# A change to a kernel

A Trainium2 kernel in Tile for eight cores. Each change is traced through the code before it is run; then its result is given, and at the end why.

## The inputs

From the reference program:

~~~python
kernel_name = 'mk_adaln_d1_jaxref_r2_8eb56f'
_drawn_inputs = setup_float32
def setup_float32(seed: int=0):
    np.random.seed(seed)
    _w = jnp.asarray
    def _L0_attn_setup():
        import jax, jax.numpy as jnp
        import numpy as np
        DIM = 512
        EPS = 1e-12
        def _rmsnorm(x, gamma):
            norm = jnp.sqrt(jnp.sum(x * x, axis=-1, keepdims=True))
            scale = jnp.asarray(np.sqrt(x.shape[-1]), x.dtype)
            return x / jnp.maximum(norm, EPS) * scale * gamma
        key = jax.random.key(0)
        k1, k2, k3 = jax.random.split(key, 3)
        b, n, d = (2, 2048, DIM)
        x = jax.random.normal(k1, (b, n, d), dtype=jnp.float32)
        w_qkva = jax.random.normal(k2, (3 * d, d), dtype=jnp.float32) * (1.0 / np.sqrt(d))
        gamma = jnp.ones((d,), dtype=jnp.float32)
        return {'x': x, 'gamma': gamma, 'w_qkva': w_qkva}
    _L0_attn_in = _L0_attn_setup()
    def _L0_ffn_setup():
        import jax, jax.numpy as jnp
        import numpy as np
        K = 2
        CAP_FACTOR = 1.25
        key = jax.random.key(0)
        ks = jax.random.split(key, 6)
        B, T, C, H, E = (8, 1024, 512, 2048, 8)
        return {'x': jax.random.normal(ks[0], (B, T, C), dtype=jnp.float32), 'Wr': jax.random.normal(ks[1], (C, E), dtype=jnp.float32) * 0.02, 'W1': jax.random.normal(ks[2], (E, C, H), dtype=jnp.float32) * 0.02, 'b1': jax.random.normal(ks[3], (E, H), dtype=jnp.float32) * 0.02, 'W2': jax.random.normal(ks[4], (E, H, C), dtype=jnp.float32) * 0.02, 'b2': jax.random.normal(ks[5], (E, C), dtype=jnp.float32) * 0.02}
    _L0_ffn_in = _L0_ffn_setup()
    _L0_c = _w((lambda *s: np.random.randn(*s).astype(np.float32) * 0.05)(4, 512))
    _L0_wmod = _w((lambda *s: np.random.randn(*s).astype(np.float32) * 0.05)(512, 6 * 512) * 512 ** (-0.5))
    _d = {'L0_attn_x': _L0_attn_in['x'], 'L0_attn_gamma': _L0_attn_in['gamma'], 'L0_attn_w_qkva': _L0_attn_in['w_qkva'], 'L0_ffn_Wr': _L0_ffn_in['Wr'], 'L0_ffn_W1': _L0_ffn_in['W1'], 'L0_ffn_b1': _L0_ffn_in['b1'], 'L0_ffn_W2': _L0_ffn_in['W2'], 'L0_ffn_b2': _L0_ffn_in['b2'], 'L0_c': _L0_c, 'L0_wmod': _L0_wmod}
    _x0 = _d['L0_attn_x']
    _d['L0_attn_x'] = jax.random.normal(jax.random.fold_in(jax.random.key(0), 1), (4, 2048, 512), dtype=_x0.dtype)
    del _x0
    return _d
def setup_float32(seed=0):
    import zlib
    import numpy as np
    out = dict(_drawn_inputs(seed))
    spreads = {'L0_attn_gamma': (1.0, 0.2)}
    factors = {'L0_ffn_Wr': 4.154,
     'L0_ffn_W1': 4.39,
     'L0_ffn_b1': 8.0,
     'L0_ffn_W2': 3.63,
     'L0_ffn_b2': 26.619}
    for name, (base, spread) in spreads.items():
        noise = np.random.default_rng([zlib.crc32(name.encode()), seed]).standard_normal(out[name].shape)
        drawn = base * np.exp(spread * noise) if base else spread * noise
        out[name] = jnp.asarray(drawn.astype(out[name].dtype))
    for name, factor in factors.items():
        out[name] = (out[name] * factor).astype(out[name].dtype)
    return out
def setup_inputs():
    return {k: jnp.asarray(v).astype(jnp.bfloat16) for k, v in setup_float32(0).items()}
~~~

## The kernel

This version passes the check below.

~~~python
import numpy as np
import concourse.bass as bass
from concourse import mybir
from concourse.libnrt import PhysicalAddress, logical_to_physical_core_id
from concourse.replica_groups import get_dma_mask_from_physical
F32 = mybir.dt.float32
F16 = mybir.dt.float16
BF16 = mybir.dt.bfloat16
I32 = mybir.dt.int32
ACT = mybir.ActivationFunctionType
ALU = mybir.AluOpType
AX = mybir.AxisListType
NB, T, D, E, H, CAP = 4, 2048, 512, 8, 2048, 320
NC = 8
TL = T // NC
SP = 107
NS = 3 * SP
ALL = ("core_a", "core_b", "hbm")
def input_shard_spec():
    return {
        "L0_attn_x": (None, ALL, None),
        "L0_ffn_W1": (ALL, None, None),
        "L0_ffn_b1": (ALL, None),
        "L0_ffn_W2": (ALL, None, None),
        "L0_ffn_b2": (ALL, None),
    }
def _tables():
    p = np.arange(128)
    t = np.arange(TL)
    f16, f32 = np.float16, np.float32
    r = np.arange(8)
    h128 = np.zeros((128, 128 + 2 * TL), f16)
    h128[:, 0:128] = np.eye(128)
    for j in range(2):
        h128[:, 128 + j * TL : 128 + (j + 1) * TL] = 2 * p[:, None] + j <= t[None, :]
    f128 = np.zeros((128, 128 + 8 + 8 + 3), f32)
    f128[:, 0:128] = np.eye(128)
    f128[:, 128:136] = r * NS - 1.0
    f128[:, 136:144] = -1e-6 * r
    f128[:SP, 144:147] = 3 * np.arange(SP)[:, None] + np.arange(3)[None, :]
    f8 = np.broadcast_to((3 * np.arange(SP)[None, :] + np.arange(3)[:, None]).reshape(1, NS), (8, NS)).astype(f32).copy()
    h8 = np.zeros((8, 17), f16)
    h8[:, 0:8] = r[:, None] < r[None, :]
    h8[:, 8:16] = r[:, None] <= r[None, :]
    h8[:, 16] = 256.0 * r
    core = np.zeros((8, 128, 104), f32)
    for c in range(8):
        m = np.zeros((8, 8), f32)
        m[:, 0:4] = ((r > 0) & (r < c))[:, None]
        m[:, 4:8] = (r < c)[:, None]
        n = np.zeros((4, 8), f32)
        n[:] = (r > 0) & (r >= c)
        core[c, :, 0:64] = m.reshape(64)
        core[c, :, 64:96] = n.reshape(32)
        core[c, :, 96:104] = r < c
    return dict(h128=h128, f128=f128, f8=f8, h8=h8, core=core)
def kernel(tc, ins, outs):
    nc = tc.nc
    V, S, G, PE = nc.vector, nc.scalar, nc.gpsimd, nc.tensor
    out = outs[0]
    x_in, gamma, wqkva = ins["L0_attn_x"], ins["L0_attn_gamma"], ins["L0_attn_w_qkva"]
    wr_in, w1_in, b1_in = ins["L0_ffn_Wr"], ins["L0_ffn_W1"], ins["L0_ffn_b1"]
    w2_in, b2_in, c_in, wmod_in = ins["L0_ffn_W2"], ins["L0_ffn_b2"], ins["L0_c"], ins["L0_wmod"]
    tb = {k: nc.inline_tensor(v, name="tbl_" + k) for k, v in _tables().items()}
    Xd = [nc.dram_tensor(f"xd{b}", [8, 128, 1024], F16) for b in range(NB)]
    Yd = [nc.dram_tensor(f"yd{b}", [8, SP, 3 * D], BF16) for b in range(NB)]
    with (
        tc.sbuf_pool(name="const", bufs=1) as K,
        tc.sbuf_pool(name="work", bufs=2) as W,
        tc.psum_pool(name="psum", bufs=2) as P,
    ):
        ev = [K.tile([64, 128], F32, name=f"ev{b}") for b in range(NB)]
        incs = [K.tile([8, TL], F16, name=f"inc{b}") for b in range(NB)]
        tots = [K.tile([8, 8], F32, name=f"tots{b}") for b in range(NB)]
        Ob = [K.tile([128, 7, 1024], BF16, name=f"Ob{i}") for i in range(2)]
        shared = [z[:] for z in ev + incs + tots + Ob] + [z[:] for z in Xd + Yd]
        pid = nc.sync.partition_id()
        xt = [K.tile([128, 2, D], BF16, name=f"x{b}") for b in range(NB)]
        def load(name, shape, dt, src, eng=None, **kw):
            t_ = K.tile(shape, dt, name=name, **kw)
            (eng or nc.sync).dma_start(out=t_[:], in_=src)
            return t_
        def loadx(b):
            nc.sync.dma_start(out=xt[b][:], in_=x_in[b].rearrange("(p j) d -> p j d", j=2))
        wraw = K.tile([128, 12, D], BF16, name="wraw", tag="w2")
        wqv = wqkva.rearrange("(m p) d -> p m d", p=128)
        def loadw(g):
            nc.sync.dma_start(out=wraw[:, 4 * g : 4 * g + 4, :], in_=wqv[:, 4 * g : 4 * g + 4, :])
        loadx(0)
        crow = load("crow", [4, D], BF16, c_in[:, :], eng=nc.scalar)
        id16t = load("id16", [128, 128], F16, tb["h128"][:, 0:128], eng=nc.scalar)
        wmv = wmod_in.rearrange("(k p) n -> p k n", p=128)
        wma = K.tile([128, 4, 1024], BF16, name="wma", tag="h1")
        nc.sync.dma_start(out=wma[:], in_=wmv[:, :, 0:1024])
        loadw(2)
        gT0 = load("gT0", [128, 4], BF16, gamma.rearrange("(k p) -> p k", p=128))
        loadw(1)
        loadw(0)
        loadx(1)
        f128 = load("f128", [128, 147], F32, tb["f128"][:, :])
        wmb = K.tile([128, 4, 2048], BF16, name="wmb", tag="w1")
        nc.sync.dma_start(out=wmb[:], in_=wmv[:, :, 1024:3072])
        wr0 = load("wr0", [128, 4, 8], BF16, wr_in.rearrange("(k p) e -> p k e", p=128))
        coret = K.tile([128, 104], F32, name="coret")
        nc.sync.dma_start(out=coret[:], in_=tb["core"][bass.ds(pid, 1), :, :].rearrange("o p f -> (o p) f"))
        loadx(2)
        Ut = load("U", [128, 2 * TL], F16, tb["h128"][:, 128:])
        f8 = load("f8", [8, NS], F32, tb["f8"][:, :])
        h8 = load("h8", [8, 17], F16, tb["h8"][:, :])
        b1T0 = load("b1T0", [128, 16], BF16, b1_in[0].rearrange("(k p) -> p k", p=128))
        b2T0 = load("b2T0", [128, 4], BF16, b2_in[0].rearrange("(k p) -> p k", p=128))
        loadx(3)
        id16, U = id16t[:], Ut[:].rearrange("p (j t) -> p j t", j=2)
        ident, rowadd, tie, slotv = f128[:, 0:128], f128[:, 128:136], f128[:, 136:144], f128[0:SP, 144:147]
        cM = coret[:, 0:64].rearrange("p (r i) -> p r i", r=8)
        cN = coret[:, 64:96].rearrange("p (i r) -> p i r", i=4)
        cB = coret[:, 96:104]
        ones32 = K.tile([128, 128], F32, name="ones32")
        zeros = K.tile([128, TL], F32, name="zeros")
        mhalf = K.tile([128, 2], F32, name="mhalf")
        idb = K.tile([128, 128], BF16, name="idb")
        gT = K.tile([128, 4], F32, name="gT")
        G.memset(mhalf[:], -0.5)
        G.memset(ones32[:], 1.0)
        G.memset(zeros[:], 0.0)
        dz = K.tile([128, 512], BF16, name="dz", tag="dz")
        V.memset(dz[:], 0.0)
        scT = K.tile([128, 4, 4], F16, name="scT")
        scB = K.tile([128, 4, 4, 128], F16, name="scB")
        modT = K.tile([128, 24, 4], F32, name="modT")
        Abc = K.tile([128, NB, D], F16, name="Abc", tag="Abc")
        Sbc = K.tile([128, NB, D], F16, name="Sbc", tag="Sbc")
        wT = K.tile([128, 4, 3 * D], F16, name="wT")
        gaT = K.tile([128, 4, 4], F32, name="gaT")
        gbT = K.tile([128, 4, 4], F32, name="gbT")
        gbb = K.tile([128, 4, 4], F32, name="gbb")
        A2s = K.tile([128, 4, 4], F32, name="A2s")
        b1T = K.tile([128, 16], F32, name="b1T")
        b2T = K.tile([128, 4], F32, name="b2T")
        wrf = K.tile([128, 4, NB, 8], F32, name="wrf")
        wx = K.tile([128, 4, NB, 2, 8], F16, name="wx")
        wsum = K.tile([128, NB, 8], F32, name="wsum")
        cst = K.tile([128, NB, 8], F32, name="cst")
        x1 = [K.tile([128, 2, D], F16, name=f"x1_{b}") for b in range(NB)]
        st = [dict() for _ in range(NB)]
        def warm(n):
            pz = P.tile([128, 512], F32, name="pz", tag="mm", bufs=4)
            for _ in range(n):
                PE.matmul(pz[:], dz[:, 0:128], dz[:], start=True, stop=True)
        def silu_c():
            sig = K.tile([4, D], F32, name="sigc")
            S.activation(sig[:], crow[:], ACT.Sigmoid)
            V.tensor_copy(idb[:], id16)
            sc = K.tile([4, D], F16, name="sc")
            V.tensor_tensor(sc[:], crow[:], sig[:], ALU.mult)
            pt = P.tile([128, 4, 4], F16, name="tpc", tag="sm")
            for k in range(4):
                PE.transpose(pt[:, k, :], sc[:, k * 128 : (k + 1) * 128], id16[0:4, 0:4])
            V.tensor_copy(scT[:], pt[:])
            V.tensor_copy(scB[:], scT[:].unsqueeze(3).to_broadcast([128, 4, 4, 128]))
            V.tensor_copy(gT[:], gT0[:])
        def modbc(b):
            for n in range(2):
                pm = P.tile([128, D], F32, name="pmb", tag="mm", bufs=4)
                for k in range(4):
                    PE.matmul(pm[:], scB[:, k, b, :], wma[:, k, n * D : (n + 1) * D], start=k == 0, stop=k == 3)
                if n == 0:
                    S.copy(Sbc[:, b, :], pm[:])
                else:
                    S.activation(Abc[:, b, :], pm[:], ACT.Identity, bias=ones32[:, 0:1])
        def w_transposes(g):
            for h in range(2):
                pw = P.tile([128, 2, 4, 128], BF16, name="pw", tag="mm", bufs=4)
                for i in range(2):
                    k = 2 * h + i
                    for m in range(4):
                        PE.transpose(pw[:, i, m, :], wraw[:, 4 * g + m, k * 128 : (k + 1) * 128], idb[:])
                for i in range(2):
                    k = 2 * h + i
                    dst, src = wT[:, k, g * D : (g + 1) * D], pw[:, i].rearrange("p m c -> p (m c)")
                    if i or g == 0:
                        S.activation(dst, src, ACT.Copy, scale=gT[:, k : k + 1])
                    else:
                        V.tensor_scalar(dst, src, gT[:, k : k + 1], None, ALU.mult)
        def mod2():
            pm = P.tile([128, 16, 4], F32, name="pm", tag="sm")
            for m in range(16):
                for k in range(4):
                    PE.matmul(pm[:, m, :], wmb[:, k, m * 128 : (m + 1) * 128], scT[:, k, :], start=k == 0, stop=k == 3)
            S.copy(modT[:, 8:24, :], pm[:])
            yield
            sgn = W.tile([128, 4, 4], F32, name="sgn")
            V.tensor_scalar(sgn[:], modT[:, 8:12, :], 0.0, 2.0, ALU.is_ge, ALU.mult)
            mag = W.tile([128, 4, 4], F32, name="mag")
            V.scalar_tensor_tensor(mag[:], modT[:, 8:12, :], -1.0, modT[:, 8:12, :], ALU.mult, ALU.max)
            V.tensor_scalar(mag[:], mag[:], 0.25, None, ALU.max)
            V.scalar_tensor_tensor(gaT[:], sgn[:], -1.0, mag[:], ALU.add, ALU.mult)
            V.tensor_scalar(A2s[:], modT[:, 16:20, :], 1.0, None, ALU.add)
            bc = [128, 4, NB, 8]
            wrb = wr0[:].unsqueeze(2).to_broadcast(bc)
            V.tensor_tensor(wrf[:], wrb, A2s[:].unsqueeze(3).to_broadcast(bc), ALU.mult)
            V.tensor_copy(wx[:, :, :, 0, :], wrf[:])
            V.tensor_tensor(wx[:, :, :, 1, :], wrf[:], wx[:, :, :, 0, :], ALU.subtract)
            wsb = K.tile(bc, F32, name="wsb")
            G.tensor_tensor(wsb[:], wrb, modT[:, 12:16, :].unsqueeze(3).to_broadcast(bc), ALU.mult)
            sgb = W.tile([128, 4, 4], F32, name="sgb")
            G.tensor_scalar(sgb[:], modT[:, 20:24, :], 0.0, 2.0, ALU.is_ge, ALU.mult)
            G.tensor_scalar(sgb[:], sgb[:], -1.0, None, ALU.add)
            mgb = W.tile([128, 4, 4], F32, name="mgb")
            G.tensor_tensor(mgb[:], sgb[:], modT[:, 20:24, :], ALU.mult)
            G.tensor_scalar(mgb[:], mgb[:], 0.25, None, ALU.max)
            G.tensor_tensor(gbT[:], sgb[:], mgb[:], ALU.mult)
            G.tensor_copy(b1T[:], b1T0[:])
            G.tensor_copy(b2T[:], b2T0[:])
            G.tensor_tensor(gbb[:], gbT[:], b2T[:].unsqueeze(2).to_broadcast([128, 4, 4]), ALU.mult)
            yield
            pc = P.tile([128, 2, NB, 8], F32, name="pc", tag="sm")
            for n, src in enumerate((wrf, wsb)):
                for k in range(4):
                    PE.matmul(pc[:, n], ones32[:], src[:, k], start=k == 0, stop=k == 3)
            S.copy(wsum[:], pc[:, 0])
            V.tensor_tensor(cst[:], pc[:, 1], tie.unsqueeze(1).to_broadcast([128, NB, 8]), ALU.add)
        def gate(later, earlier):
            dep = mybir.DependencyInfo(mybir.DependencyClass.Sync, mybir.DependencyReason.DATA)
            tc.add_manual_dep(later.ins, earlier.ins.name, dep, reason="gate")
        def s1(b):
            src = xt[b]
            bs = W.tile([128, 2, 6], F32, name="bs")
            mv = W.tile([128, 2, 2], F32, name="mv")
            for j in range(2):
                V.bn_stats(bs[:, j, :], src[:, j, :])
            for j in range(2):
                V.bn_aggr(mv[:, j, :], bs[:, j, :])
            ve = W.tile([128, 2], F32, name="ve")
            V.tensor_scalar(ve[:], mv[:, :, 1], 1e-5, None, ALU.add)
            rs = W.tile([128, 2], F32, name="rs")
            G.tensor_tensor(rs[:], ve[:], mhalf[:], ALU.pow)
            yield
            nm = W.tile([128, 2], F32, name="nm")
            V.scalar_tensor_tensor(nm[:], mv[:, :, 0], -1.0, rs[:], ALU.mult, ALU.mult)
            h = W.tile([128, 2, D], F16, name="h")
            for j in range(2):
                if b:
                    S.activation(h[:, j, :], src[:, j, :], ACT.Identity, bias=nm[:, j : j + 1], scale=rs[:, j : j + 1])
                else:
                    V.tensor_scalar(h[:, j, :], src[:, j, :], rs[:, j : j + 1], nm[:, j : j + 1], ALU.mult, ALU.add)
            yield
            sq = W.tile([128, D], BF16, name="sq", bufs=1)
            n2 = W.tile([128, 2], F32, name="n2")
            for j in range(2):
                V.tensor_tensor(h[:, j, :], h[:, j, :], Abc[:, b, :], ALU.mult)
                V.tensor_tensor(h[:, j, :], h[:, j, :], Sbc[:, b, :], ALU.add)
                S.activation(sq[:], h[:, j, :], ACT.Square, accum_out=n2[:, j : j + 1])
            yield
            nx = W.tile([128, 2], F32, name="nx")
            V.tensor_scalar(nx[:], n2[:], 1e-24, None, ALU.max)
            rn = W.tile([128, 2], F32, name="rn")
            G.tensor_tensor(rn[:], nx[:], mhalf[:], ALU.pow)
            yield
            tp = P.tile([128, 4, 2, 128], F16, name="tp1", tag="tp")
            for j in range(2):
                V.tensor_scalar(h[:, j, :], h[:, j, :], rn[:, j : j + 1], float(np.sqrt(512.0)), ALU.mult, ALU.mult)
                for k in range(4):
                    PE.transpose(tp[:, k, j, :], h[:, j, k * 128 : (k + 1) * 128], id16)
            hn = W.tile([128, 4, TL], F16, name="hn")
            S.copy(hn[:].rearrange("q k (p j) -> q k j p", j=2), tp[:])
            st[b]["hn"] = hn
            yield
        def s1x(b):
            tp = P.tile([128, 4, 2, 128], BF16, name="tpx", tag="tp")
            for j in range(2):
                for k in range(4):
                    PE.transpose(tp[:, k, j, :], xt[b][:, j, k * 128 : (k + 1) * 128], idb[:])
            xT = W.tile([128, 4, 2, 128], BF16, name="xT")
            S.copy(xT[:], tp[:])
            st[b]["xT"] = xT
        def s2(b):
            hn = st[b]["hn"]
            a = W.tile([128, 4, TL], F32, name="a", bufs=1)
            loc = W.tile([128, 4, TL], F16, name="loc")
            pr = W.tile([128, 4, TL], F16, name="pr")
            q = W.tile([128, 4, TL], F16, name="q")
            def mm(dst, m):
                for k in range(4):
                    PE.matmul(dst, wT[:, k, m * 128 : (m + 1) * 128], hn[:, k, :], start=k == 0, stop=k == 3)
            for k in range(4):
                pm = P.tile([128, 2, TL], F32, name="pak", tag="mm", bufs=4)
                mm(pm[:, 0, :], 8 + k)
                mm(pm[:, 1, :], 4 + k)
                S.activation(a[:, k, :], pm[:, 0, :], ACT.Sigmoid)
                V.tensor_tensor_scan(loc[:, k, :], a[:, k, :], pm[:, 1, :], 0.0, ALU.mult, ALU.add)
                V.tensor_tensor_scan(pr[:, k, :], a[:, k, :], zeros[:], 1.0, ALU.mult, ALU.add)
                yield
            mk = W.tile([128, 8], F32, name="mk")
            V.tensor_copy(mk[:, 0:4], pr[:, :, TL - 1])
            V.tensor_copy(mk[:, 4:8], loc[:, :, TL - 1])
            pk = P.tile([8, 128], F32, name="pk", tag="sm")
            PE.transpose(pk[:], mk[:], ident)
            msg = W.tile([8, 128], F32, name="msg")
            V.tensor_copy(msg[:], pk[:])
            send(b, 0, ev[b][:], msg[:], repeat="R i c -> S (R i) c")
            yield
            for h in range(2):
                pm = P.tile([128, 2, TL], F32, name="pq", tag="mm", bufs=4)
                mm(pm[:, 0, :], 2 * h)
                mm(pm[:, 1, :], 2 * h + 1)
                for i in range(2):
                    k = 2 * h + i
                    S.activation(q[:, k, :], pm[:, i, :], ACT.Copy, scale=gaT[:, k, b : b + 1])
            yield
            ql = W.tile([128, 4, TL], F16, name="ql")
            qp = W.tile([128, 4, TL], F16, name="qp")
            V.tensor_tensor(ql[:], q[:], loc[:], ALU.mult)
            V.tensor_tensor(qp[:], q[:], pr[:], ALU.mult)
            st[b].update(ql=ql, qp=qp)
            yield
        def s3(b):
            ql, qp, xT = st[b]["ql"], st[b]["qp"], st[b]["xT"]
            qlj = ql[:].rearrange("c k (p j) -> c k j p", j=2)
            qpj = qp[:].rearrange("c k (p j) -> c k j p", j=2)
            pl = P.tile([128, 2, 16], F32, name="pl", tag="sm")
            px = []
            for j in range(2):
                p_ = P.tile([128, D], F32, name="px", tag="mm", bufs=4)
                px.append(p_)
                PE.matmul(p_[:], idb[:], xt[b][:, j, :], start=True, stop=False)
                for k in range(4):
                    PE.matmul(p_[:, k * 128 : (k + 1) * 128], qlj[:, k, j, :], id16, start=False, stop=False)
            yield
            recv(b, 0, ev[b][:])
            ct = P.tile([128, 8, 8], F32, name="ct", tag="sm")
            PE.transpose(ct[:].rearrange("p r i -> p (r i)"), ev[b][:], ident[0:64, 0:64])
            cm = W.tile([128, 8, 8], F32, name="cm")
            V.tensor_tensor(cm[:].rearrange("p i r -> p r i"), ct[:], cM, ALU.mult)
            V.tensor_tensor(cm[:, 0:4], cm[:, 0:4], cN, ALU.add)
            sc9 = W.tile([128, 4, 8], F32, name="sc9")
            V.tensor_tensor_scan(
                sc9[:].rearrange("p k r -> p (k r)"), cm[:, 0:4].rearrange("p k r -> p (k r)"), cm[:, 4:8].rearrange("p k r -> p (k r)"), 0.0, ALU.mult, ALU.add
            )
            gc = sc9[:, :, 7]
            dgc = W.tile([128, 4, 128], F16, name="dgc")
            for k in range(4):
                V.tensor_scalar(dgc[:, k, :], id16, sc9[:, k, 7:8], None, ALU.mult)
            wc = W.tile([128, 4, 8], F16, name="wc")
            V.tensor_tensor(wc[:], wrf[:, :, b, :], gc.unsqueeze(2).to_broadcast([128, 4, 8]), ALU.mult)
            yield
            for j in range(2):
                for k in range(4):
                    PE.matmul(px[j][:, k * 128 : (k + 1) * 128], qpj[:, k, j, :], dgc[:, k, :], start=False, stop=k == 3)
            for j in range(2):
                for k in range(4):
                    PE.matmul(pl[:, j, :], xT[:, k, j, :], wx[:, k, b].rearrange("p h e -> p (h e)"), start=k == 0, stop=False)
                for k in range(4):
                    PE.matmul(pl[:, j, :], qlj[:, k, j, :], wx[:, k, b].rearrange("p h e -> p (h e)"), start=False, stop=False)
                for k in range(4):
                    PE.matmul(pl[:, j, 0:8], qpj[:, k, j, :], wc[:, k, :], start=False, stop=k == 3)
            yield
            bs = W.tile([128, 2, 6], F32, name="bs")
            mv = W.tile([128, 2, 2], F32, name="mv")
            for j in range(2):
                V.bn_stats(bs[:, j, :], px[j][:])
            for j in range(2):
                V.bn_aggr(mv[:, j, :], bs[:, j, :])
            ve = W.tile([128, 2], F32, name="ve")
            V.tensor_scalar(ve[:], mv[:, :, 1], 1e-5, None, ALU.add)
            rs = W.tile([128, 2], F32, name="rs")
            G.tensor_tensor(rs[:], ve[:], mhalf[:], ALU.pow)
            nm = W.tile([128, 2], F32, name="nm")
            V.tensor_scalar(nm[:], mv[:, :, 0], -1.0, None, ALU.mult)
            lr = W.tile([128, 2, 8], F32, name="lr")
            V.tensor_copy(lr[:], pl[:, :, 8:16])
            V.tensor_tensor(lr[:], pl[:, :, 0:8], lr[:], ALU.add)
            for j in range(2):
                V.scalar_tensor_tensor(lr[:, j, :], wsum[:, b, :], nm[:, j : j + 1], lr[:, j, :], ALU.mult, ALU.add)
            yield
            nmr = W.tile([128, 2], F32, name="nmr")
            V.tensor_tensor(nmr[:], nm[:], rs[:], ALU.mult)
            xr = W.tile([128, 2, D], F16, name="xr")
            for j in range(2):
                S.activation(xr[:, j, :], px[j][:], ACT.Identity, bias=nmr[:, j : j + 1], scale=rs[:, j : j + 1])
            l = W.tile([128, 2, 8], F32, name="l")
            for j in range(2):
                V.scalar_tensor_tensor(l[:, j, :], lr[:, j, :], rs[:, j : j + 1], cst[:, b, :], ALU.mult, ALU.add)
            mx = W.tile([128, 2, 8], F32, name="mx")
            for j in range(2):
                V.max(mx[:, j, :], l[:, j, :])
            m1 = mx[:, :, 0:1].to_broadcast([128, 2, 8])
            m2 = mx[:, :, 1:2].to_broadcast([128, 2, 8])
            sel = K.tile([128, 2, 8], F16, name=f"sel{b}")
            V.tensor_tensor(sel[:], l[:], m2, ALU.is_ge)
            yield
            pi = P.tile([8, TL], F32, name="pi", tag="sm")
            for j in range(2):
                PE.matmul(pi[:], sel[:, j, :], U[:, j, :], start=j == 0, stop=j == 1)
            it = W.tile([8, TL], F16, name="it")
            V.tensor_copy(it[:], pi[:])
            tl = W.tile([8, 1], F32, name="tl")
            V.tensor_copy(tl[:], pi[:, TL - 1 : TL])
            send(b, 1, incs[b][:], it[:], rearrange="R S t -> S R t")
            send(b, 3, Xd[b][:], xr[:].rearrange("p j d -> p (j d)"), repeat="R p f -> S R p f")
            send(b, 2, tots[b][:], tl[:], repeat="R e c -> S e (R c)")
            for j in range(2):
                S.copy(x1[b][:, j, :], px[j][:])
            yield
            oh1 = K.tile([128, 2, 8], F32, name=f"oh1_{b}")
            V.tensor_tensor(oh1[:], l[:], m1, ALU.is_equal)
            d = W.tile([128, 2, 8], F32, name="d")
            V.tensor_tensor(d[:], l[:], m1, ALU.subtract)
            s_ = W.tile([128, 2, 8], F32, name="s_")
            S.activation(s_[:], d[:], ACT.Sigmoid)
            om = W.tile([128, 2, 8], F32, name="om")
            V.tensor_scalar(om[:], s_[:], -1.0, 1.0, ALU.mult, ALU.add)
            V.reciprocal(om[:], om[:])
            ex = W.tile([128, 2, 8], F32, name="ex")
            V.tensor_tensor(ex[:], s_[:], om[:], ALU.mult)
            z = W.tile([128, 2], F32, name="z")
            V.tensor_reduce(z[:], ex[:], AX.X, ALU.add)
            V.reciprocal(z[:], z[:])
            pe_ = K.tile([128, 2, 8], F32, name=f"prob{b}")
            V.tensor_tensor(pe_[:], ex[:], z[:].unsqueeze(2).to_broadcast([128, 2, 8]), ALU.mult)
            st[b].update(sel=sel, oh1=oh1, prob=pe_)
            yield
        def s4(b):
            inc = incs[b]
            recv(b, 1, inc[:])
            po = P.tile([8, 2], F32, name="po", tag="sm")
            for i in range(2):
                PE.matmul(po[:, i : i + 1], h8[:, 8 * i : 8 * i + 8], inc[:, TL - 1 : TL], start=True, stop=True)
            of = W.tile([8, 2], F32, name="of")
            V.tensor_copy(of[:], po[:])
            g1 = W.tile([8, NS], F32, name="g1", bufs=1)
            V.tensor_scalar(g1[:], f8[:], of[:, 1:2], None, ALU.is_ge)
            oh = W.tile([8, 3, SP], F16, name="ohr")
            V.scalar_tensor_tensor(oh[:].rearrange("p s q -> p (s q)"), f8[:], of[:, 0:1], g1[:], ALU.is_ge, ALU.subtract)
            rh = W.tile([8, 2], F16, name="rh")
            V.tensor_copy(rh[:, 0:1], of[:, 0:1])
            V.tensor_copy(rh[:, 1:2], h8[:, 16:17])
            yield
            pa = P.tile([SP, 3, 2], F32, name="pa", tag="sm")
            for s in range(3):
                PE.matmul(pa[:, s, :], oh[:, s, :], rh[:], start=True, stop=True)
            thr = W.tile([SP, 3], F32, name="thr")
            V.tensor_tensor(thr[:], slotv, pa[:, :, 0], ALU.subtract)
            bas = W.tile([SP, 3], F32, name="bas")
            V.tensor_copy(bas[:], pa[:, :, 1])
            cnt = W.tile([SP, 3], F32, name="cnt")
            jk = W.tile([SP, TL], BF16, name="jk", bufs=1)
            for s in range(3):
                pb = P.tile([SP, TL], F32, name="pb", tag="sm" if s == 2 else "tp")
                PE.matmul(pb[:], oh[:, s, :], inc[:], start=True, stop=True)
                V.tensor_scalar(jk[:], pb[:], thr[:, s : s + 1], 0.0, ALU.is_le, ALU.add, accum_out=cnt[:, s : s + 1])
            tk = W.tile([SP, 3], F32, name="tk")
            V.tensor_tensor(tk[:], cnt[:], bas[:], ALU.add)
            ix = W.tile([SP, 3], I32, name="ix")
            V.tensor_scalar(ix[:], tk[:], float(T - 1), None, ALU.min)
            recv(b, 3, Xd[b][:])
            xg = W.tile([SP, 3, D], F16, name="xg")
            rows = Xd[b][:].rearrange("r p (j d) -> (r p j) d", j=2)
            for s in range(3):
                G.indirect_dma_start(xg[:, s, :], None, rows, bass.IndirectOffsetOnAxis(ap=ix[:, s : s + 1], axis=0))
            st[b]["xg"] = xg
            yield
        def s4b(b):
            xg = st[b]["xg"]
            hT = W.tile([128, 4, NS], BF16, name="hT")
            for h in range(2):
                tp = P.tile([128, 2, 324], F16, name="tp3", tag="tp")
                for i in range(2):
                    k = 2 * h + i
                    for s in range(3):
                        PE.transpose(tp[:, i, s * 108 : s * 108 + SP], xg[:, s, k * 128 : (k + 1) * 128], id16[0:SP, 0:SP])
                for i in range(2):
                    k = 2 * h + i
                    dst = hT[:, k, :].rearrange("c (s q) -> c s q", s=3)
                    src = tp[:, i].rearrange("c (s q) -> c s q", s=3)[:, :, 0:SP]
                    sc_, bi = A2s[:, k, b : b + 1], modT[:, 12 + k, b : b + 1]
                    if i:
                        S.activation(dst, src, ACT.Identity, bias=bi, scale=sc_)
                    else:
                        st[b]["hTi"] = V.tensor_scalar(dst, src, sc_, bi, ALU.mult, ALU.add)
            st[b]["hT"] = hT
            yield
        def s5(b):
            hT = st[b]["hT"]
            h1 = K.tile([128, 16, NS], BF16, name="h1", tag="h1")
            for m in range(16):
                ph = P.tile([128, NS], F32, name="ph", tag="mm", bufs=4)
                for k in range(4):
                    PE.matmul(ph[:], w1[:, k, m * 128 : (m + 1) * 128], hT[:, k, :], start=k == 0, stop=k == 3)
                S.activation(h1[:, m, :], ph[:], ACT.Relu, bias=b1T[:, m : m + 1])
                yield
            yT = W.tile([128, 4, NS], BF16, name="yT", bufs=1)
            for c in range(4):
                py = P.tile([128, NS], F32, name="py", tag="mm", bufs=4)
                for k in range(16):
                    PE.matmul(py[:], w2[:, k, c * 128 : (c + 1) * 128], h1[:, k, :], start=k == 0, stop=k == 15)
                    if k % 4 == 3 and k < 15:
                        yield
                S.activation(yT[:, c, :], py[:], ACT.Identity, bias=gbb[:, c, b : b + 1], scale=gbT[:, c, b : b + 1])
                yield
            st[b]["yT"] = yT
        def s5b(b):
            yT = st[b]["yT"]
            ys = W.tile([SP, 3, D], BF16, name="ys")
            for s in range(3):
                tp = P.tile([SP, 4, 128], BF16, name="tp4", tag="tp")
                for c in range(4):
                    PE.transpose(tp[:, c, :], yT[:, c, s * SP : (s + 1) * SP], idb[:])
                (V.tensor_copy if s == 1 else S.copy)(ys[:, s, :], tp[:].rearrange("p c d -> p (c d)"))
            send(b, 4, Yd[b][:], ys[:].rearrange("p s d -> p (s d)"), repeat="R p f -> S R p f")
            gate(cc.last_trigger, st[b - 2]["od"] if b >= 2 else st[b]["ob0"])
            yield
        def s6(b):
            recv(b, 2, tots[b][:])
            om_ = W.tile([8, 8], F32, name="offm")
            V.tensor_tensor(om_[:], tots[b][:], cB[0:8, :], ALU.mult)
            o1 = W.tile([8, 1], F32, name="o1")
            V.tensor_reduce(o1[:], om_[:], AX.X, ALU.add)
            dg8 = W.tile([8, 8], F32, name="dg8")
            V.tensor_scalar(dg8[:], ident[0:8, 0:8], o1[:], None, ALU.mult)
            yield
            pp = P.tile([128, 2, 8], F32, name="pp", tag="sm")
            sel, oh1, prob = st[b]["sel"], st[b]["oh1"], st[b]["prob"]
            for j in range(2):
                for i in range(2):
                    PE.matmul(pp[:, j, :], U[:, i, :].rearrange("q (p j) -> q j p", j=2)[:, j, :], sel[:, i, :], start=i == 0, stop=False)
                PE.matmul(pp[:, j, :], ones32[0:8, :], dg8[:], start=False, stop=True)
            yield
            ke = W.tile([128, 2, 8], F32, name="ke")
            V.tensor_scalar(ke[:], pp[:], float(CAP), None, ALU.is_le)
            ro = W.tile([128, 2, 8], F32, name="ro")
            V.tensor_tensor(ro[:], pp[:], rowadd.unsqueeze(1).to_broadcast([128, 2, 8]), ALU.add)
            mk = W.tile([128, 2, 2, 8], F32, name="mk2")
            V.tensor_tensor(mk[:, 0], oh1[:], ke[:], ALU.mult)
            V.tensor_tensor(mk[:, 1], sel[:], ke[:], ALU.mult)
            V.tensor_tensor(mk[:, 1], mk[:, 1], mk[:, 0], ALU.subtract)
            tmp = W.tile([128, 2, 2, 8], F32, name="tmp2")
            V.tensor_tensor(tmp[:], mk[:], ro[:].unsqueeze(1).to_broadcast([128, 2, 2, 8]), ALU.mult)
            fi = W.tile([128, 2, 2], F32, name="fi")
            V.tensor_reduce(fi[:], tmp[:], AX.X, ALU.add)
            ci = K.tile([128, 2, 2], I32, name=f"ci{b}")
            V.tensor_copy(ci[:], fi[:])
            tmp3 = W.tile([128, 2, 2, 8], F32, name="tmp3")
            V.tensor_tensor(tmp3[:], mk[:], prob[:].unsqueeze(1).to_broadcast([128, 2, 2, 8]), ALU.mult)
            wt = K.tile([128, 2, 2], F32, name=f"wt{b}")
            V.tensor_reduce(wt[:], tmp3[:], AX.X, ALU.add)
            st[b].update(ci=ci, wt=wt)
            yield
        def s7(b):
            ci, wt = st[b]["ci"], st[b]["wt"]
            recv(b, 4, Yd[b][:])
            yrows = Yd[b][:].rearrange("r p (s d) -> (r p s) d", s=3)
            ob = K.tile([128, 2, D], BF16, name="ob", tag="Sbc")
            yg = K.tile([128, 2, 2, D], BF16, name="yg", tag="Abc")
            for j in range(2):
                for i in range(2):
                    G.indirect_dma_start(yg[:, j, i, :], None, yrows, bass.IndirectOffsetOnAxis(ap=ci[:, i, j : j + 1], axis=0))
            yield
            for j in range(2):
                V.scalar_tensor_tensor(x1[b][:, j, :], yg[:, j, 0, :], wt[:, 0, j : j + 1], x1[b][:, j, :], ALU.mult, ALU.add)
                V.scalar_tensor_tensor(ob[:, j, :], yg[:, j, 1, :], wt[:, 1, j : j + 1], x1[b][:, j, :], ALU.mult, ALU.add)
            flat = ob[:].rearrange("p j d -> p (j d)")
            ow = Ob[b % 2]
            nc.sync.dma_start(out=out[b, 0:TL].rearrange("(p j) d -> p (j d)", j=2), in_=flat)
            sem = cc.sems[6 * b + 5]
            for arm in tc.SwitchCoreId([mybir.EngineType.Pool], n=128):
                r = arm.logical % 8
                if r:
                    to = peer(arm, 0)
                    cc.remote_dma(ow[:, r - 1, :], flat, remote_sem=sem, pid=to.pnc, routing_id=to.rid, dma_engine_mask=get_dma_mask_from_physical(arm.pa.phys, to.phys))
                else:
                    n = sum(get_dma_mask_from_physical(peer(arm, q).phys, arm.pa.phys).bit_count() for q in range(1, 8))
                    cc.wait_inc(sem, n, acquire=[ow[:]])
            yield
        def peer(arm, r):
            log = arm.logical - arm.logical % 8 + r
            return PhysicalAddress.from_phys(logical_to_physical_core_id(log, arm.node_id_4), node_id=arm.node_id_4)
        def s8(b):
            od = nc.sync.dma_start(out=out[b, TL:].rearrange("(r p j) d -> p r (j d)", r=7, j=2), in_=Ob[b % 2][:])
            st[b]["od"] = od
            yield
        with (
            tc.collective(replica_groups=[list(range(8))], shared_outs=shared, sems=6 * NB) as cc,
            tc.manual_schedule(),
        ):
            incv = {}
            def send(b, i, dst, src, **kw):
                incv[b, i] = cc.remote_dma_broadcast_einops(dst, src, remote_sem=cc.sems[6 * b + i], **kw)
            def recv(b, i, dst):
                cc.wait_inc(cc.sems[6 * b + i], incv[b, i], acquire=[dst])
            gens = {}
            fns = dict(s1=s1, s2=s2, s3=s3, s4=s4, s4b=s4b, s5=s5, s5b=s5b, s6=s6, s7=s7, s8=s8)
            def adv(name, n=1):
                if name not in gens:
                    f, b = name.split(".")
                    gens[name] = fns[f](int(b))
                for _ in range(n):
                    if next(gens[name], 1) == 1:
                        return False
                return True
            def full(name):
                while adv(name):
                    pass
            def seq(*items):
                for it in items:
                    if isinstance(it, tuple):
                        adv(*it)
                    elif callable(it):
                        it()
                    else:
                        full(it)
            m2 = mod2()
            fns["s1x"] = lambda b: iter([s1x(b)])
            fns["m2"] = lambda b: m2
            fns["mb"] = lambda b: iter([modbc(b)])
            def obz(i):
                st[i]["ob0"] = nc.sync.dma_start(out=Ob[i][:].rearrange("p r f -> p (r f)"), in_=w1_in[0].rearrange("(p r) h -> p (r h)", r=4)[:, 0:7168])
                gate(st[i]["ob0"], st[0]["hTi"])
            fns["obz"] = lambda b: iter([obz(b)])
            fns["wt"] = lambda b: iter([w_transposes(b)])
            fns["warm"] = lambda b: iter([warm(b)])
            def run(txt):
                for it in txt.split():
                    adv(it)
            def weave(main, txt):
                aux = [it.split(":") for it in txt.split()]
                step = 0
                while True:
                    while aux and int(aux[0][0]) <= step:
                        adv(aux.pop(0)[1])
                    if not adv(main):
                        break
                    step += 1
                for it in aux:
                    adv(it[1])
            warm(6)
            silu_c()
            run("s1.0 mb.0 warm.4 s1.0 s1.0 wt.2 s1.0 wt.1 warm.4 s1.0 warm.4 s2.0 s2.0 s2.0 s2.0 wt.0 s1x.0 s2.0 m2.0 m2.0 s2.0 m2.0 mb.1 s2.0 s3.0 s1.1 s3.0 warm.6 s3.0")
            w1 = load("w1", [128, 4, H], BF16, w1_in[0].rearrange("(k p) h -> p k h", p=128), tag="w1")
            w2 = load("w2", [128, 16, D], BF16, w2_in[0].rearrange("(k p) c -> p k c", p=128), tag="w2")
            run("mb.2 s3.0 warm.10 s3.0 s3.0 s1.1 mb.3 s1.1 s1.1 s1.1 s4.0 s2.1 s2.1 s4.0 s2.1 s2.1 s2.1 s2.1 s2.1 s1x.1 s3.1 s3.0 s4b.0")
            weave("s5.0", "0:s3.1 1:obz.0 1:obz.1 2:s1.2 3:s3.1 5:s3.1 7:s1.2 9:s3.1 10:s1.2 12:s3.1 13:s1.2 15:s1.2 16:s4.1 18:s2.2 20:s4.1 21:s2.2 22:s2.2 23:s2.2 24:s1x.2 27:s2.2 28:s3.1 29:s2.2 30:s4b.1 31:s2.2")
            weave("s5.1", "0:s3.2 2:s5b.0 3:s3.2 5:s1.3 6:s3.2 8:s3.2 10:s1.3 12:s3.2 13:s1.3 15:s3.2 16:s1.3 18:s1.3 19:s4.2 21:s2.3 23:s4.2 24:s2.3 25:s2.3 26:s2.3 26:s1x.3 27:s6.0 29:s2.3 29:s6.0 30:s3.2 30:s2.3 31:s4b.2 31:s2.3 31:s6.0")
            weave("s5.2", "0:s3.3 2:s5b.1 3:s3.3 4:s7.0 6:s3.3 8:s3.3 12:s3.3 13:s7.0 15:s3.3 16:s8.0 18:s6.1 19:s4.3 20:s6.1 22:s4.3 23:s6.1 24:s7.1 25:s3.3 31:s4b.3 31:s7.1")
            weave("s5.3", "2:s5b.2 3:s8.1 4:s6.2 6:s6.2 8:s6.2 9:s6.3 11:s6.3 13:s6.3 16:s7.2 24:s7.2 28:s8.2")
            run("s5b.3 s7.3 s7.3 s8.3")
            for name in list(gens):
                assert not adv(name), name
~~~

## The check

Each version is built for the chip and then run in the instruction-level simulator with its race detector on. The run must end, and the outputs must be finite and agree with the reference within bounds. A version can fail by a data race, a semaphore race, a deadlock, NaN or inf, wrong values, a read of memory that it has not written, or a refusal by the build. The simulator fills memory that was never written with NaN and refuses most reads of bytes that still belong to an earlier tile. Tile gives a tile its slot at its first write; tiles of one tag take their slots in the order in which the code first writes them, while other ready work may be reordered; a deadlock over slots is found when the kernel is built. The race detector takes semaphore waits and drains, with what follows from them, as order. Queue order serves between TensorE's matmuls and transposes, except in the row-tile case below; on another engine it does not order a compute instruction's write after an earlier compute instruction's read, whatever the distance. It also counts as data races, when nothing orders them, two engines on one PSUM bank and 32-partition quadrant, reads included; two matmuls from different row tiles of one tiling mode into one bank and quadrant; and two Pool instructions in which different Q7 cores both read or both write the same 16 partitions, the cores being counted from each operand's start partition. A wait on an engine's compute instruction covers its earlier compute instructions. Most reads of SBUF or PSUM bytes last written under another tensor's name are refused, padding included.

## Change 1, to the kernel above

~~~diff
--- before.py
+++ after.py
@@ -37,8 +37,8 @@
     f128[:, 0:128] = np.eye(128)
     f128[:, 128:136] = r * NS - 1.0
     f128[:, 136:144] = -1e-6 * r
-    f128[:SP, 144:147] = 3 * np.arange(SP)[:, None] + np.arange(3)[None, :]
-    f8 = np.broadcast_to((3 * np.arange(SP)[None, :] + np.arange(3)[:, None]).reshape(1, NS), (8, NS)).astype(f32).copy()
+    f128[:SP, 144:147] = np.arange(SP)[:, None] + SP * np.arange(3)[None, :]
+    f8 = np.broadcast_to(np.arange(NS)[None, :], (8, NS)).astype(f32).copy()
     h8 = np.zeros((8, 17), f16)
     h8[:, 0:8] = r[:, None] < r[None, :]
     h8[:, 8:16] = r[:, None] <= r[None, :]
@@ -63,7 +63,7 @@
     w2_in, b2_in, c_in, wmod_in = ins["L0_ffn_W2"], ins["L0_ffn_b2"], ins["L0_c"], ins["L0_wmod"]
     tb = {k: nc.inline_tensor(v, name="tbl_" + k) for k, v in _tables().items()}
     Xd = [nc.dram_tensor(f"xd{b}", [8, 128, 1024], F16) for b in range(NB)]
-    Yd = [nc.dram_tensor(f"yd{b}", [8, SP, 3 * D], BF16) for b in range(NB)]
+    Yd = [nc.dram_tensor(f"yd{b}", [8, 3, SP, D], BF16) for b in range(NB)]
     with (
         tc.sbuf_pool(name="const", bufs=1) as K,
         tc.sbuf_pool(name="work", bufs=2) as W,
@@ -108,7 +108,7 @@
         f8 = load("f8", [8, NS], F32, tb["f8"][:, :])
         h8 = load("h8", [8, 17], F16, tb["h8"][:, :])
         b1T0 = load("b1T0", [128, 16], BF16, b1_in[0].rearrange("(k p) -> p k", p=128))
-        b2T0 = load("b2T0", [128, 4], BF16, b2_in[0].rearrange("(k p) -> p k", p=128))
+        b2r = load("b2r", [1, D], BF16, b2_in[:, :])
         loadx(3)
         id16, U = id16t[:], Ut[:].rearrange("p (j t) -> p j t", j=2)
         ident, rowadd, tie, slotv = f128[:, 0:128], f128[:, 128:136], f128[:, 136:144], f128[0:SP, 144:147]
@@ -133,10 +133,13 @@
         wT = K.tile([128, 4, 3 * D], F16, name="wT")
         gaT = K.tile([128, 4, 4], F32, name="gaT")
         gbT = K.tile([128, 4, 4], F32, name="gbT")
-        gbb = K.tile([128, 4, 4], F32, name="gbb")
+        gbB = K.tile([128, NB, D], F16, name="gbB")
+        ones16 = K.tile([128, 128], F16, name="ones16")
+        oneb = K.tile([1, SP], BF16, name="oneb")
+        G.memset(ones16[:], 1.0)
+        G.memset(oneb[:], 1.0)
         A2s = K.tile([128, 4, 4], F32, name="A2s")
         b1T = K.tile([128, 16], F32, name="b1T")
-        b2T = K.tile([128, 4], F32, name="b2T")
         wrf = K.tile([128, 4, NB, 8], F32, name="wrf")
         wx = K.tile([128, 4, NB, 2, 8], F16, name="wx")
         wsum = K.tile([128, NB, 8], F32, name="wsum")
@@ -168,6 +171,14 @@
                     S.copy(Sbc[:, b, :], pm[:])
                 else:
                     S.activation(Abc[:, b, :], pm[:], ACT.Identity, bias=ones32[:, 0:1])
+        def gbbc(b):
+            dg = W.tile([128, 4, 128], F16, name="dgb", bufs=1)
+            G.tensor_tensor(dg[:], id16.unsqueeze(1).to_broadcast([128, 4, 128]), gbT[:, :, b].unsqueeze(2).to_broadcast([128, 4, 128]), ALU.mult)
+            yield
+            pg = P.tile([128, D], F32, name="pg", tag="mm", bufs=4)
+            PE.matmul(pg[:], ones16[:], dg[:].rearrange("p k c -> p (k c)"), start=True, stop=True)
+            S.copy(gbB[:, b, :], pg[:])
+            yield
         def w_transposes(g):
             for h in range(2):
                 pw = P.tile([128, 2, 4, 128], BF16, name="pw", tag="mm", bufs=4)
@@ -211,8 +222,6 @@
             G.tensor_scalar(mgb[:], mgb[:], 0.25, None, ALU.max)
             G.tensor_tensor(gbT[:], sgb[:], mgb[:], ALU.mult)
             G.tensor_copy(b1T[:], b1T0[:])
-            G.tensor_copy(b2T[:], b2T0[:])
-            G.tensor_tensor(gbb[:], gbT[:], b2T[:].unsqueeze(2).to_broadcast([128, 4, 4]), ALU.mult)
             yield
             pc = P.tile([128, 2, NB, 8], F32, name="pc", tag="sm")
             for n, src in enumerate((wrf, wsb)):
@@ -489,27 +498,19 @@
                     PE.matmul(ph[:], w1[:, k, m * 128 : (m + 1) * 128], hT[:, k, :], start=k == 0, stop=k == 3)
                 S.activation(h1[:, m, :], ph[:], ACT.Relu, bias=b1T[:, m : m + 1])
                 yield
-            yT = W.tile([128, 4, NS], BF16, name="yT", bufs=1)
-            for c in range(4):
-                py = P.tile([128, NS], F32, name="py", tag="mm", bufs=4)
+            ys = W.tile([SP, 3, D], BF16, name="ys")
+            for t in range(3):
+                py = P.tile([SP, D], F32, name="py", tag="mm", bufs=4)
+                PE.matmul(py[:], oneb[:], b2r[:], start=True, stop=False)
                 for k in range(16):
-                    PE.matmul(py[:], w2[:, k, c * 128 : (c + 1) * 128], h1[:, k, :], start=k == 0, stop=k == 15)
-                    if k % 4 == 3 and k < 15:
+                    PE.matmul(py[:], h1[:, k, t * SP : (t + 1) * SP], w2[:, k, :], start=False, stop=k == 15)
+                    if k % 3 == 2 and k < 15:
                         yield
-                S.activation(yT[:, c, :], py[:], ACT.Identity, bias=gbb[:, c, b : b + 1], scale=gbT[:, c, b : b + 1])
+                V.tensor_tensor(ys[:, t, :], py[:], gbB[0:SP, b, :], ALU.mult)
+                send(b, 4, Yd[b][:, t], ys[:, t, :], repeat="R p f -> S R p f")
+                if t == 0:
+                    gate(cc.last_trigger, st[b - 2]["od"] if b >= 2 else st[b]["ob0"])
                 yield
-            st[b]["yT"] = yT
-        def s5b(b):
-            yT = st[b]["yT"]
-            ys = W.tile([SP, 3, D], BF16, name="ys")
-            for s in range(3):
-                tp = P.tile([SP, 4, 128], BF16, name="tp4", tag="tp")
-                for c in range(4):
-                    PE.transpose(tp[:, c, :], yT[:, c, s * SP : (s + 1) * SP], idb[:])
-                (V.tensor_copy if s == 1 else S.copy)(ys[:, s, :], tp[:].rearrange("p c d -> p (c d)"))
-            send(b, 4, Yd[b][:], ys[:].rearrange("p s d -> p (s d)"), repeat="R p f -> S R p f")
-            gate(cc.last_trigger, st[b - 2]["od"] if b >= 2 else st[b]["ob0"])
-            yield
         def s6(b):
             recv(b, 2, tots[b][:])
             om_ = W.tile([8, 8], F32, name="offm")
@@ -549,47 +550,56 @@
         def s7(b):
             ci, wt = st[b]["ci"], st[b]["wt"]
             recv(b, 4, Yd[b][:])
-            yrows = Yd[b][:].rearrange("r p (s d) -> (r p s) d", s=3)
+            yrows = Yd[b][:].rearrange("r s p d -> (r s p) d")
             ob = K.tile([128, 2, D], BF16, name="ob", tag="Sbc")
             yg = K.tile([128, 2, 2, D], BF16, name="yg", tag="Abc")
             for j in range(2):
                 for i in range(2):
                     G.indirect_dma_start(yg[:, j, i, :], None, yrows, bass.IndirectOffsetOnAxis(ap=ci[:, i, j : j + 1], axis=0))
             yield
+            ow = Ob[b % 2]
+            last = b == NB - 1
             for j in range(2):
                 V.scalar_tensor_tensor(x1[b][:, j, :], yg[:, j, 0, :], wt[:, 0, j : j + 1], x1[b][:, j, :], ALU.mult, ALU.add)
                 V.scalar_tensor_tensor(ob[:, j, :], yg[:, j, 1, :], wt[:, 1, j : j + 1], x1[b][:, j, :], ALU.mult, ALU.add)
-            flat = ob[:].rearrange("p j d -> p (j d)")
-            ow = Ob[b % 2]
-            nc.sync.dma_start(out=out[b, 0:TL].rearrange("(p j) d -> p (j d)", j=2), in_=flat)
-            sem = cc.sems[6 * b + 5]
+                if last:
+                    nc.sync.dma_start(out=out[b, 0:TL].rearrange("(p j) d -> p j d", j=2)[:, j, :], in_=ob[:, j, :])
+                    collect(cc.sems[7 * b + 5 + j], ow[:, :, j * D : (j + 1) * D], ob[:, j, :])
+            if not last:
+                flat = ob[:].rearrange("p j d -> p (j d)")
+                nc.sync.dma_start(out=out[b, 0:TL].rearrange("(p j) d -> p (j d)", j=2), in_=flat)
+                collect(cc.sems[7 * b + 5], ow[:], flat)
+            yield
+        def collect(sem, dst, src):
             for arm in tc.SwitchCoreId([mybir.EngineType.Pool], n=128):
                 r = arm.logical % 8
                 if r:
                     to = peer(arm, 0)
-                    cc.remote_dma(ow[:, r - 1, :], flat, remote_sem=sem, pid=to.pnc, routing_id=to.rid, dma_engine_mask=get_dma_mask_from_physical(arm.pa.phys, to.phys))
+                    cc.remote_dma(dst[:, r - 1, :], src, remote_sem=sem, pid=to.pnc, routing_id=to.rid, dma_engine_mask=get_dma_mask_from_physical(arm.pa.phys, to.phys))
                 else:
                     n = sum(get_dma_mask_from_physical(peer(arm, q).phys, arm.pa.phys).bit_count() for q in range(1, 8))
-                    cc.wait_inc(sem, n, acquire=[ow[:]])
-            yield
+                    cc.wait_inc(sem, n, acquire=[dst])
         def peer(arm, r):
             log = arm.logical - arm.logical % 8 + r
             return PhysicalAddress.from_phys(logical_to_physical_core_id(log, arm.node_id_4), node_id=arm.node_id_4)
         def s8(b):
-            od = nc.sync.dma_start(out=out[b, TL:].rearrange("(r p j) d -> p r (j d)", r=7, j=2), in_=Ob[b % 2][:])
-            st[b]["od"] = od
+            if b < NB - 1:
+                st[b]["od"] = nc.sync.dma_start(out=out[b, TL:].rearrange("(r p j) d -> p r (j d)", r=7, j=2), in_=Ob[b % 2][:])
+            else:
+                for j in range(2):
+                    nc.sync.dma_start(out=out[b, TL:].rearrange("(r p j) d -> p r j d", r=7, j=2)[:, :, j, :], in_=Ob[b % 2][:, :, j * D : (j + 1) * D])
             yield
         with (
-            tc.collective(replica_groups=[list(range(8))], shared_outs=shared, sems=6 * NB) as cc,
+            tc.collective(replica_groups=[list(range(8))], shared_outs=shared, sems=7 * NB) as cc,
             tc.manual_schedule(),
         ):
             incv = {}
             def send(b, i, dst, src, **kw):
-                incv[b, i] = cc.remote_dma_broadcast_einops(dst, src, remote_sem=cc.sems[6 * b + i], **kw)
+                incv[b, i] = incv.get((b, i), 0) + cc.remote_dma_broadcast_einops(dst, src, remote_sem=cc.sems[7 * b + i], **kw)
             def recv(b, i, dst):
-                cc.wait_inc(cc.sems[6 * b + i], incv[b, i], acquire=[dst])
+                cc.wait_inc(cc.sems[7 * b + i], incv[b, i], acquire=[dst])
             gens = {}
-            fns = dict(s1=s1, s2=s2, s3=s3, s4=s4, s4b=s4b, s5=s5, s5b=s5b, s6=s6, s7=s7, s8=s8)
+            fns = dict(s1=s1, s2=s2, s3=s3, s4=s4, s4b=s4b, s5=s5, s6=s6, s7=s7, s8=s8)
             def adv(name, n=1):
                 if name not in gens:
                     f, b = name.split(".")
@@ -617,6 +627,7 @@
                 st[i]["ob0"] = nc.sync.dma_start(out=Ob[i][:].rearrange("p r f -> p (r f)"), in_=w1_in[0].rearrange("(p r) h -> p (r h)", r=4)[:, 0:7168])
                 gate(st[i]["ob0"], st[0]["hTi"])
             fns["obz"] = lambda b: iter([obz(b)])
+            fns["gb"] = gbbc
             fns["wt"] = lambda b: iter([w_transposes(b)])
             fns["warm"] = lambda b: iter([warm(b)])
             def run(txt):
@@ -639,10 +650,10 @@
             w1 = load("w1", [128, 4, H], BF16, w1_in[0].rearrange("(k p) h -> p k h", p=128), tag="w1")
             w2 = load("w2", [128, 16, D], BF16, w2_in[0].rearrange("(k p) c -> p k c", p=128), tag="w2")
             run("mb.2 s3.0 warm.10 s3.0 s3.0 s1.1 mb.3 s1.1 s1.1 s1.1 s4.0 s2.1 s2.1 s4.0 s2.1 s2.1 s2.1 s2.1 s2.1 s1x.1 s3.1 s3.0 s4b.0")
-            weave("s5.0", "0:s3.1 1:obz.0 1:obz.1 2:s1.2 3:s3.1 5:s3.1 7:s1.2 9:s3.1 10:s1.2 12:s3.1 13:s1.2 15:s1.2 16:s4.1 18:s2.2 20:s4.1 21:s2.2 22:s2.2 23:s2.2 24:s1x.2 27:s2.2 28:s3.1 29:s2.2 30:s4b.1 31:s2.2")
-            weave("s5.1", "0:s3.2 2:s5b.0 3:s3.2 5:s1.3 6:s3.2 8:s3.2 10:s1.3 12:s3.2 13:s1.3 15:s3.2 16:s1.3 18:s1.3 19:s4.2 21:s2.3 23:s4.2 24:s2.3 25:s2.3 26:s2.3 26:s1x.3 27:s6.0 29:s2.3 29:s6.0 30:s3.2 30:s2.3 31:s4b.2 31:s2.3 31:s6.0")
-            weave("s5.2", "0:s3.3 2:s5b.1 3:s3.3 4:s7.0 6:s3.3 8:s3.3 12:s3.3 13:s7.0 15:s3.3 16:s8.0 18:s6.1 19:s4.3 20:s6.1 22:s4.3 23:s6.1 24:s7.1 25:s3.3 31:s4b.3 31:s7.1")
-            weave("s5.3", "2:s5b.2 3:s8.1 4:s6.2 6:s6.2 8:s6.2 9:s6.3 11:s6.3 13:s6.3 16:s7.2 24:s7.2 28:s8.2")
-            run("s5b.3 s7.3 s7.3 s8.3")
+            weave("s5.0", "0:gb.0 0:s3.1 1:obz.0 1:obz.1 2:s1.2 3:s3.1 4:gb.0 4:gb.1 5:s3.1 7:s1.2 8:gb.1 8:gb.2 9:s3.1 10:s1.2 12:s3.1 12:gb.2 12:gb.3 14:gb.3 13:s1.2 15:s1.2 16:s4.1 18:s2.2 20:s4.1 21:s2.2 22:s2.2 23:s2.2 24:s1x.2 27:s2.2 28:s3.1 29:s2.2 30:s4b.1 31:s2.2")
+            weave("s5.1", "0:s3.2 3:s3.2 5:s1.3 6:s3.2 8:s3.2 10:s1.3 12:s3.2 13:s1.3 15:s3.2 16:s1.3 18:s1.3 19:s4.2 21:s2.3 23:s4.2 24:s2.3 25:s2.3 26:s2.3 26:s1x.3 27:s6.0 29:s2.3 29:s6.0 30:s3.2 30:s2.3 31:s4b.2 31:s2.3 31:s6.0")
+            weave("s5.2", "0:s3.3 3:s3.3 4:s7.0 6:s3.3 8:s3.3 12:s3.3 13:s7.0 15:s3.3 16:s8.0 18:s6.1 19:s4.3 20:s6.1 22:s4.3 23:s6.1 24:s7.1 25:s3.3 31:s4b.3 31:s7.1")
+            weave("s5.3", "3:s8.1 4:s6.2 6:s6.2 8:s6.2 9:s6.3 11:s6.3 13:s6.3 16:s7.2 24:s7.2 28:s8.2")
+            run("s7.3 s7.3 s8.3")
             for name in list(gens):
                 assert not adv(name), name
~~~

### Trace

1. Hunks in order.
- `_tables`: `slotv` and `f8` now number slots as SP*s + q.
- `Yd`: shape [8, 3, SP, D].
- Load `b2r` [1, 512] replaces `b2T0`.
- New tiles `gbB`, `ones16`, `oneb`, with two Pool memsets; `gbb` and `b2T` go.
- New `gbbc`: tile `dgb` (bufs=1), PSUM `pg` on tag "mm".
- `mod2` loses two Pool instructions.
- `s5` computes tokens on partitions, writes `ys`, and sends three times on semaphore index 4; `s5b` goes.
- `s7`/`collect`/`s8`: the last batch is split into two halves, with semaphores 7*b+5 and 7*b+6.
- `sems=7 * NB`; `send` sums increments; the weave strings change.

2. Do table, gather, FFN and return row agree on the slot? `f8` column s*107+q holds s*107+q, and `oh` is viewed as (s q), so `oh[:, s, q]` selects slot 107s+q. `slotv[q, s]` = q+107s, so the threshold is for the same slot. `xg[q, s]` goes to `hT` column s*107+q. `h1[:, k, t*SP:(t+1)*SP]` puts slot 107t+q on partition q, and `Yd` viewed "(r s p) d" gives row 321r+107t+q. `rowadd` = 321r-1 with 1-based positions gives 321r+slot. First slot 0: row 321r. Slot 150: t=1, q=43, row 321r+150. Slot 320: t=2, q=106, row 321r+320. All agree.

3. Does the arithmetic hold? Before: py*gb + gb*b2. Now the first matmul writes ones·b2 with `start=True`, sixteen more add, and Vector multiplies by `gbB`. In `gbbc`, dg[p,k,c] = id[p,c]*gbT[p,k,b]; summing over p with `ones16` leaves gb of channel 128k+c at column 128k+c on every partition. F16 rounding of gb is about 2^-11, below the BF16 rounding of `ys`. The values match.

4. Are the new operands legal? `py` is [107, 512] F32, exactly 2 KiB, one bank. The bias matmul has K=1, lhsT [1,107] and rhs [1,512], both BF16 at partition 0. The accumulating ones are [128,107] by [128,512], BF16. The K=1 matmul starts at row 0, as do the full-height ones, so no second row position arises, and PE order serves. The `start=True` clear covers the bank over ceil(107/32)=4 quadrants, and only one group is open in it. `V.tensor_tensor(ys, py, gbB)` has one PSUM input, and the Trainium skill's PSUM page allows one such input on VectorE. The Pool instruction in `gbbc` touches only SBUF.

5. Who writes each new name first? `b2r`: the sync load of the [1, 512] shard. `oneb`, `ones16`: Pool memsets ahead of use. `gbT`: second part of `mod2`, run by the second `m2.0` in the opening schedule, ahead of `gb.0`. `gbB` b=0..3: second advances at steps 4, 8, 12 and 14 of s5.0. First read of `gbB`: s5.0's t=0.

6. Step count of `s5`: 16 yields for m, then per t the yields at k=2,5,8,11,14 plus one, so 6; total 34. Step 16 starts t=0, and step 21 does its multiply and send; t=1 ends at 27, t=2 at 33. Largest aux index is 31, so every aux item runs. The out-of-order "14:gb.3 13:s1.2" only delays `s1.2` to step 14. Each `gb` has two yields and two advances, so the final assert sees exhausted generators. `s7` still has two yields.

7. Does the gate find its instruction? s5.0 and s5.1 need `ob0`: obz at step 1 of s5.0. s5.2 at step 21 needs `st[0]["od"]`: `s8.0` at step 16. s5.3 at 21 needs `st[1]["od"]`: `s8.1` at 3. No missing key. Can it cycle? `od` of batch 0 depends on the collect in `s7.0` at step 13, whose Yd sends were issued in s5.0. Every core has that same order, and no edge points forward.

8. Only t=0 is gated; can a peer write Ob on core 0 early? A peer's `s7(b)` first does `recv(b, 4, ...)` with `incv[b, 4]`, now the sum of all three broadcasts. Since that sum is everything ever added to that semaphore, the wait cannot be met by t=1 and t=2 alone; core 0's t=0 increments are required, and their trigger follows the gated wait. So the Ob write stays ordered after `od` or `ob0`. The same argument disposes of a semaphore race: no subset of increments meets the wait. The DMA page warns of an intermediate count with two DMAs on one semaphore; here the only wait is for the full sum.

9. Semaphore indices: maximum 7*3+6 = 27, below 28. For b<3 index 6 stays unused. The last halves use 26 and 27, separate from each other.

10. Last batch: j=0 sends `ob[:, 0, :]` into `ow[:, r-1, 0:512]`, j=1 into 512:1024; source and destination are [128, 512]. Core 0 acquires each half and `s8` reads each half into rows of its own j; out halves are disjoint. Vector's j=1 write goes to `ob[:, 1]`, not the bytes in flight. Core 0's Pool sits on half 0 and then on half 1; peers need nothing from core 0 by then. No hang.

11. PSUM slots: "mm" 4, "sm" 2, "tp" 2. In s5.0 steps 4 to 12, `px` holds two, `ph` one, `pg` one, the last two released by ACT promptly. `s3.1`'s copies free `px` at step 12, `s3.2`'s and `s3.3`'s at 15; `py` begins at 16. It then shares with `s2` tiles only. `dgb` with bufs=1: `gb.1` writes at step 4 after `gb.0`'s matmul was emitted. `ys` has two slots.

12. Space, bytes per partition, padded to 32. const before: about 131,168. Change: minus 32+32+64, plus 4096+256+224+1024 = +5472, giving 136,640. work: double-buffered 32,320*2 = 64,640; single ones 4096+1024+1312+512 plus `dgb` 1024 = 7,968 (`yT` 2592 gone). Total 209,248 against 224 KiB minus 16 KiB, about 208 KiB, from the SBUF page. It fits by about 3,600; any reserve by the collective is not printed.

13. Weighing: slots, gates, sums and halves all close. The riskiest access is a peer's write into core 0's Ob after a gate on only one of three sends; `incv.get((b, i), 0) + ...` closes it. Residual doubt lies in the tight SBUF space and in the unseen broadcast helper taking the strided `Yd[b][:, t]`. The forecast is a pass.

Verdict before the run: it passes the check (chance of passing: 84 in 100).

### Result

The version passed the check.

## Why change 1 passed

A near version deadlocked:

~~~text
concourse.bass_interp.DeadlockException: Deadlock detected!
Tile dgb_926 (needed by I-927, InstTensorTensor from kernel.py::176) is waiting for a slot of tag 'dgb' (without tag= or offset=, a tile's tag is its name) of pool 'work' (bufs=1); all of that tag's slots are held by dgb_924.
If the tiles on a line above must be live at the same time, raise bufs= for their tag or give some of them another tag.
Core 0, ins I-929, InstTensorTensor from kernel.py::176 deadlocked waiting for instruction I-927, InstTensorTensor from kernel.py::176 to start in instruction I-929
[cut]
~~~

From that version to this one:

~~~diff
--- before.py
+++ after.py
@@ -651,5 +651,5 @@
             w2 = load("w2", [128, 16, D], BF16, w2_in[0].rearrange("(k p) c -> p k c", p=128), tag="w2")
             run("mb.2 s3.0 warm.10 s3.0 s3.0 s1.1 mb.3 s1.1 s1.1 s1.1 s4.0 s2.1 s2.1 s4.0 s2.1 s2.1 s2.1 s2.1 s2.1 s1x.1 s3.1 s3.0 s4b.0")
-            weave("s5.0", "0:gb.0 0:gb.1 0:gb.2 0:gb.3 0:s3.1 1:gb.0 1:obz.0 1:obz.1 2:gb.1 2:gb.2 2:gb.3 2:s1.2 3:s3.1 5:s3.1 7:s1.2 9:s3.1 10:s1.2 12:s3.1 13:s1.2 15:s1.2 16:s4.1 18:s2.2 20:s4.1 21:s2.2 22:s2.2 23:s2.2 24:s1x.2 27:s2.2 28:s3.1 29:s2.2 30:s4b.1 31:s2.2")
+            weave("s5.0", "0:gb.0 0:s3.1 1:obz.0 1:obz.1 2:s1.2 3:s3.1 4:gb.0 4:gb.1 5:s3.1 7:s1.2 8:gb.1 8:gb.2 9:s3.1 10:s1.2 12:s3.1 12:gb.2 12:gb.3 14:gb.3 13:s1.2 15:s1.2 16:s4.1 18:s2.2 20:s4.1 21:s2.2 22:s2.2 23:s2.2 24:s1x.2 27:s2.2 28:s3.1 29:s2.2 30:s4b.1 31:s2.2")
             weave("s5.1", "0:s3.2 3:s3.2 5:s1.3 6:s3.2 8:s3.2 10:s1.3 12:s3.2 13:s1.3 15:s3.2 16:s1.3 18:s1.3 19:s4.2 21:s2.3 23:s4.2 24:s2.3 25:s2.3 26:s2.3 26:s1x.3 27:s6.0 29:s2.3 29:s6.0 30:s3.2 30:s2.3 31:s4b.2 31:s2.3 31:s6.0")
             weave("s5.2", "0:s3.3 3:s3.3 4:s7.0 6:s3.3 8:s3.3 12:s3.3 13:s7.0 15:s3.3 16:s8.0 18:s6.1 19:s4.3 20:s6.1 22:s4.3 23:s6.1 24:s7.1 25:s3.3 31:s4b.3 31:s7.1")
~~~

It could most easily break at `dg = W.tile([128, 4, 128], F16, name="dgb", bufs=1)`. The single slot is written in the first advance of `gbbc` and read by the `pg` matmul in the second. The kernel runs under `tc.manual_schedule()`, and the code writes its instructions in the order of the advances.

The near version opened its weave with `0:gb.0 0:gb.1 0:gb.2 0:gb.3`, and put the second advances at steps 1 and 2. The second `dgb` write therefore came before the matmul that frees the first tile. The message says this: `dgb_926`, needed by I-927, waits for a slot held by `dgb_924`, and I-929 waits for I-927 to start. By the issue order I-927 is likely `gb.1` and I-929 `gb.2`.

This version writes `0:gb.0`, `4:gb.0 4:gb.1`, `8:gb.1 8:gb.2`, `12:gb.2 12:gb.3`, `14:gb.3`. Each matmul is emitted before the next `dgb` is written, so one slot suffices.

The deciding rule, that a tile needs a free slot at its first write, is Tile's and is shown by the message. The near version gave no program, so nothing reached a chip.

The trace in hindsight. The forecast was right. Step 11 decided it: "`gb.1` writes at step 4 after `gb.0`'s matmul was emitted". It gives the slot one sentence, while step 13 ranks the Ob gate as the riskiest place; step 8's argument for that gate holds on recounting.

Step 10 is false in "Core 0's Pool sits on half 0 and then on half 1": `cc.wait_inc` here executes nothing and holds no engine; later accesses to the acquired buffers, here the reads in `s8`, wait for the count. The conclusion of no hang stands.

Step 12 recounts to 131,168, 136,640, 64,640, 7,968 and 209,248 bytes, leaving about 3,600. The pass settles its doubt over a reserve, and step 13's over the strided `Yd[b][:, t]`.

To carry over. When a new helper split over several schedule steps uses a tile with `bufs=1` under a manual schedule, check that each tile's last reader is emitted before the next call's first write.
